# A change to a kernel

A Trainium2 kernel in raw Bass. Each change is traced through the code before it is run; then its result is given, and at the end why.

## The inputs

From the reference program:

~~~python
kernel_name = 'mk_adaln_d2_jaxref_r8_a43de1'
~~~

The reference program's inputs, by name, type and shape:

~~~text
L0_attn_x: float32 [8, 256, 256]
L0_attn_w_qkv: float32 [256, 6144]
L0_attn_w_out: float32 [2048, 256]
L0_ffn_lut: float32 [16]
L0_ffn_gate_idx: int32 [688, 256]
L0_ffn_up_idx: int32 [688, 256]
L0_ffn_down_idx: int32 [256, 688]
L0_c: float32 [8, 256]
L0_wmod: float32 [256, 1536]
L1_attn_Wqkv: float32 [256, 768]
L1_attn_Wproj: float32 [256, 256]
L1_attn_lambda_q1: float32 [8]
L1_attn_lambda_k1: float32 [8]
L1_attn_lambda_q2: float32 [8]
L1_attn_lambda_k2: float32 [8]
L1_ffn_gate_w: float32 [8, 256]
L1_ffn_w1: float32 [8, 352, 256]
L1_ffn_w2: float32 [8, 256, 176]
L1_c: float32 [8, 256]
L1_wmod: float32 [256, 1536]
~~~

## The kernel

This version passes the check below. Parts that the changes do not touch are left out, as marked.

~~~python
from contextlib import ExitStack
import concourse.bass as bass
from concourse import mybir
F32 = mybir.dt.float32
F32R = mybir.dt.float32r
I32 = mybir.dt.int32
ALU = mybir.AluOpType
ACT = mybir.ActivationFunctionType
AX = mybir.AxisListType.X
P = 128
B, T, C = 8, 256, 256
CC = C // P
TT = T // P
# ... lines 14 to 16 left out
FK = -(-INTER // P)
FP = FK * P
H1, D1 = 16, 8
SCALE1 = D1 ** -0.5
LAMBDA_INIT = 0.8 - 0.6 * 2.718281828459045 ** (-0.3)
EPS = 1e-5
# ... lines 23 to 28 stand in the diff
RING = 3
NEG = -(2.0 ** 100)
FLAT_B = 2 * CC * FP + FK * C
# ... lines 32 to 34 left out
def repeat(ap, axis, n):
    ap = ap.unsqueeze(axis)
    shape = list(ap.shape)
    shape[axis] = n
    return ap.broadcast_to(shape)
def program(nc, x_in, c_t0, c_t1, wmod0, wmod1, wqkv0, wout0, lut_b, ffn_idx, w_c, w_vp, lam_v, gatew, w_gu, w_d, out,
            phases=4):
    ctx = ExitStack()
    with ctx:
        def sb(name, shape, dt=F32):
            return ctx.enter_context(nc.sbuf_tensor(name, shape, dt))
        per, ahead = {}, {}
        def sem(name, events=1, head=0):
            made = ctx.enter_context(nc.semaphore(name))
            per[name], ahead[name] = events, head
            names[id(made)] = name
            return made
        def at(s, step, n=0):
            name = names[id(s)]
            return step * per[name] + (n + 1 + ahead[name])
        names = {}
        bank = [ctx.enter_context(nc.psum_tensor(f"bank{i}", [P, 512], F32)) for i in range(8)]
        tr_ps, y_ps = bank[6], bank[7]
# ... lines 58 to 60 left out
        ident = sb("ident", [P, P])
# ... lines 62 to 68 left out
        x_next = sb("x_next", [P, TT, C])
        xn = sb("xn", [P, TT, C])
        x_out = xn
        h_f = sb("h_f", [P, CC, T])
        y_t = sb("y_t", [P, CC, T])
# ... lines 74 to 77 left out
        mhalf = sb("mhalf", [P, 32])
# ... lines 79 to 88 left out
        low_q = sb("low_q", [P, 1])
        low_k = sb("low_k", [P, 1])
        lam_sb = sb("lam_sb", [P, 4, D1])
        lam_p = sb("lam_p", [P, 2, D1])
        lam_e = sb("lam_e", [P, 2])
        nlam = sb("nlam", [P, 1])
# ... lines 95 to 100 stand in the diff
        gw_sb = sb("gw_sb", [P, CC, E1])
        r_max = sb("r_max", [P, TT])
# ... lines 103 to 106 left out
        W = sb("W", [P, 32768], F32R)
        h = sb("h", [P, 2, CC, T], F32R)
        qk = sb("qk", [P, 2, 2, 2, T], F32R)
# ... lines 110 to 112 left out
        mask_r = sb("mask_r", [P, P], F32R)
        ident_r = sb("ident_r", [P, P], F32R)
# ... lines 115 to 122 left out
        WC = W[:, C0:C0 + 8192].rearrange("p (l m c n) -> p l m c n", l=2, m=4, c=CC)
        WVP = W[:, C0 + 8192:C0 + 10240].rearrange("p (l n) -> p l n", l=2)
        WV1 = WVP[:, :, 0:512].rearrange("p l (c n) -> p l c n", c=CC)
        WP1 = WVP[:, :, 512:1024].rearrange("p l (c n) -> p l c n", c=CC)
# ... lines 127 to 130 left out
        WDD = W[:, 0:2 * EK * C].rearrange("p (l n) -> p l n", l=2)
# ... lines 132 to 136 left out
        sg = work[:, 0:512].rearrange("p (s n) -> p s n", s=2)
        guf = work[:, 512:1024].rearrange("p (s n) -> p s n", s=2)
# ... lines 139 to 144 stand in the diff
        r_eq = work[:, 1408:1536].rearrange("p (t e j) -> p t e j", t=TT, e=E1)
        comb_r = qk[0:E1, 0, :, 0, :]
# ... lines 147 to 157 left out
        x_load = sem("x_load", 16, 16)
# ... lines 159 to 166 left out
        h_ok = sem("h_ok")
        y_full = sem("y_full")
        y_ev = sem("y_ev", 1, OFF)
        yt_full = sem("yt_full")
        x_moved = sem("x_moved", 1, OFF)
        gate_ok = sem("gate_ok")
        p_carrier = sem("p_carrier")
        carrier = sem("carrier")
        sp_carrier = sem("sp_carrier")
        dcom2 = sem("dcom2")
# ... lines 177 to 201 left out
        qk_full, qk_hi, qk_lo = sem("qk_full", H0), sem("qk_hi", H0), sem("qk_lo", H0, OFF)
        s_full, s_max, s_exp = sem("s_full", H0), sem("s_max", H0), sem("s_exp", H0, OFF)
        s_rden, s_norm = sem("s_rden", H0), sem("s_norm", H0)
        pt_full, pt_hi, pt_lo = sem("pt_full", H0), sem("pt_hi", H0), sem("pt_lo", H0, OFF)
        o_full, o_hi, o_lo = sem("o_full", H0), sem("o_hi", H0), sem("o_lo", H0, OFF)
        v_full, v_hi, v_lo = sem("v_full", 8), sem("v_hi", 8), sem("v_lo", 8, OFF)
# ... lines 208 to 217 left out
        gu_full, gu_silu, gu_mul = sem("gu_full", FK), sem("gu_silu", FK), sem("gu_mul", FK, OFF)
        gu_hi, gu_lo, down_done = sem("gu_hi", FK), sem("gu_lo", FK, OFF), sem("down_done", FK - 1)
        eg_full, eg_silu, eg_up, eg_mul = sem("eg_full", EK), sem("eg_silu", EK), sem("eg_up", EK), sem("eg_mul", EK, OFF)
        eg_hi, eg_lo, edown = sem("eg_hi", EK), sem("eg_lo", EK, OFF), sem("edown", EK - 1)
        bc_full = sem("bc_full", EK)
        lg_full, lg_max, lg_exp, cb_ok, cbt_full, cb_hi, cb_lo = (
            sem("lg_full"), sem("lg_max"), sem("lg_exp"), sem("cb_ok"), sem("cbt_full"), sem("cb_hi"), sem("cb_lo", 1, OFF))
        dr_chain = sem("dr_chain", 7)
        v1_full, v1_ok = sem("v1_full"), sem("v1_ok", 1, OFF)
        c_full, c_hi, c_ok = sem("c_full", 8), sem("c_hi", 8), sem("c_ok", 8, OFF)
        e_full, e_max, e_exp, e_diff = sem("e_full", H1), sem("e_max", H1), sem("e_exp", H1, OFF), sem("e_diff", H1)
# ... lines 229 to 235 stand in the diff
            sp.sem_inc(x_load, 16)
            x9 = x_in.rearrange("(s t p) c -> s p t c", t=TT, p=P)
            sp.dma_start(x_cur[:, :, :], x9[0]).then_inc(x_first, 16)
            for n in range(N_A):
# ... lines 240 to 245 left out
                if n == RING:
                    sp.dma_start(x_next[:, :, :], x9[1]).then_inc(x_first, 16)
# ... lines 248 to 265 left out
        def _(pool):
# ... lines 267 to 273 left out
            def rstd_stage(s):
                pool.wait_ge(var_ok, at(var_ok, s))
                nc.gpsimd.tensor_tensor(rstd[:, :], ve[:, :], mhalf[:, 0:TT], ALU.pow).then_inc(rstd_ok, 1)
# ... lines 277 to 310 left out
            if phases > 1:
# ... lines 312 to 332 left out
                for b in range(B):
# ... lines 334 to 339 left out
                    if b in (0, 1):
                        for m in (2 * b, 2 * b + 1):
                            for c in range(CC):
                                src = repeat(q[:, m, c].rearrange("p (h d) -> p h d", d=D1), 2, 4)
                                hi = WC[:, 0, m, c].rearrange("p (h r d) -> p h r d", r=4, d=D1)
                                lo = WC[:, 1, m, c].rearrange("p (h r d) -> p h r d", r=4, d=D1)
# ... lines 346 to 360 left out
                        split_flat(n, WGU, k * PIECE, later[k][2], wd_ok)
                    rstd_stage(B + b + 1)
# ... lines 363 to 369 stand in the diff
                            link(nc.gpsimd.affine_select(out=flat[0:E1, 0:EI], in_=flat[0:E1, 0:EI], compare_op=cmp,
                                                         fill=0.0, base=base, pattern=[[sign, EI]],
                                                         channel_multiplier=-sign * I1))
                        link(nc.gpsimd.tensor_copy(sel, flat[0:E1, 0:EI]))
                    if 1 <= b <= 3:
                        lo = (b - 1) * PIECE
                        width = min(PIECE, EK * C - lo)
                        pool.dma_start(raw[:, b % 2, 0:width], w_d[:, lo:lo + width]).then_inc(idx_in, 16)
                        pool.wait_ge(idx_in, 16 * (B + b))
                        link(nc.gpsimd.tensor_copy(WDD[:, 0, lo:lo + width], raw[:, b % 2, 0:width]))
# ... lines 380 to 388 stand in the diff
        @block.scalar
        def _(act):
            act.sem_inc(s_exp, OFF)
            act.sem_inc(e_exp, OFF)
            act.sem_inc(t_ok, OFF)
            act.sem_inc(v1_ok, OFF)
            act.sem_inc(y_ev, OFF)
# ... lines 396 to 399 left out
            for n in range(N_MOD, N_A):
# ... lines 401 to 403 left out
                act.activation(wa(n, 0), slot(n, dim), ACT.Copy,
                               scale=SCALE0 if k < 12 and k % 3 == 0 else 1.0).then_inc(raw_hi, 1)
            def prep(s):
                act.wait_ge(xnt_full, at(xnt_full, s))
                act.wait_ge(mod_cp, at(mod_cp, s))
                for part in (h[:, 0], h_f):
                    for c in range(CC):
# ... lines 411 to 417 stand in the diff
                    last = nc.scalar.activation(y_t[:, c, :], y_ps[:, c * T:(c + 1) * T], ACT.Copy,
                                                scale=gate_now[:, c:c + 1])
                last.then_inc(y_ev, 1)
            prep(0)
            act.wait_ge(lam_ok, 1)
            nc.scalar.activation(lam_e[:, :], lam_e[:, :], ACT.Exp).then_inc(lam_exp, 1)
            with act.Fori(0, B) as b:
                for i in range(H0 + 3):
                    if 3 <= i:
# ... lines 427 to 430 left out
                        nc.scalar.activation(ot[:, n % 4, 0, :], bank[4][:, 0:T], ACT.Copy).then_inc(o_hi, 1)
# ... lines 432 to 458 left out
            if phases > 1:
                for n in range(NB):
                    lo, width = n * PIECE, min(PIECE, FLAT_B - n * PIECE)
                    act.wait_ge(raw2_in[n % RING], 16 * (n // RING + 1))
                    nc.scalar.activation(WB[:, 0, lo:lo + width], raw[:, n % RING, 0:width], ACT.Copy).then_inc(bc_hi, 1)
                with act.Fori(0, B) as b:
                    for k in range(FK + 1):
# ... lines 466 to 468 left out
                        if k == FK - 1:
                            prep(b + B + 1)
                        if k >= 1:
                            act.wait_ge(gu_mul, at(gu_mul, b, k - 1))
                            if k >= 5:
                                act.wait_ge(down_done, at(down_done, b, k - 5))
                            nc.scalar.activation(gu_slot(k - 1, 0), guf[:, (k - 1) % 2, :], ACT.Copy).then_inc(gu_hi, 1)
# ... lines 476 to 514 stand in the diff
                    for t in range(TT):
                        last = nc.scalar.activation(r_e[:, t, :], bank[3][:, t * E1:(t + 1) * E1], ACT.Exp,
                                                    bias=r_max[:, t:t + 1])
                    last.then_inc(lg_exp, 1)
                    for k in range(EK + 1):
# ... lines 520 to 522 left out
                        if k == 0:
                            act.wait_ge(cbt_full, at(cbt_full, b))
                            nc.scalar.activation(comb_r[:, 0], bank[3][0:E1, 0:T], ACT.Copy).then_inc(cb_hi, 1)
                        if k == EK - 1:
                            prep(b + 3 * B + 1)
                        if k >= 1:
                            act.wait_ge(eg_mul, at(eg_mul, b, k - 1))
                            if k >= 5:
                                act.wait_ge(edown, at(edown, b, k - 5))
                            nc.scalar.activation(gu_slot(k - 1, 0), guf[:, (k - 1) % 2, :], ACT.Copy).then_inc(eg_hi, 1)
                    finish(b + 3 * B)
        @block.vector
        def _(dve):
            seq = [0]
            def link(ins):
# ... lines 538 to 544 stand in the diff
                dve.wait_ge(mod_ps, 3 * (l + 1))
                src = bank[l][:, 0:96].rearrange("p (u k b) -> p u b k", u=2, k=6)
# ... lines 547 to 549 left out
            link(nc.vector.tensor_scalar(mod[:, :, 2:4], mod[:, :, 2:4], 1.0, None, ALU.add))
            gt = probs[:, 0].rearrange("p t n -> p (t n)")[:, 0:2 * (STEPS + 2)].rearrange("p (s k) -> p s k", k=2)
            ga = mod[:, :, 4:6]
            link(nc.vector.tensor_scalar(gt, ga, 0.0, 2.0, ALU.is_ge, ALU.mult))
            link(nc.vector.tensor_scalar(gt, gt, -1.0, None, ALU.add))
            link(nc.vector.tensor_tensor(ga, ga, gt, ALU.mult))
# ... lines 556 to 578 left out
            def prep(s, x, waits=True):
                n = [0]
                def step_link(ins):
                    n[0] += 1
                    ins.then_inc(dcom, 1)
                    dve.wait_ge(dcom, s * 2 + n[0])
                nc.vector.tensor_copy(mod_now[:, :], mod[:, s, 0:4]).then_inc(mod_cp, 1)
                for t in range(TT):
                    last = nc.vector.bn_stats(stats[:, t, :], x[:, t, :])
                step_link(last)
                dve.sem_inc(carrier, 1)
                for t in range(TT):
                    last = nc.vector.bn_aggr(mv[:, t, :], stats[:, t, :])
                step_link(last)
                nc.vector.tensor_scalar(ve[:, :], mv[:, :, 1], EPS, None, ALU.add).then_inc(var_ok, 1)
                dve.wait_ge(x_store, at(x_store, s - 2, 15))
                dve.sem_inc(carrier, 1)
                dve.wait_ge(rstd_ok, at(rstd_ok, s))
                for t in range(TT):
                    last = nc.vector.tensor_scalar(xn[:, t, :], x[:, t, :], mv[:, t, 0:1], rstd[:, t:t + 1],
                                                   ALU.subtract, ALU.mult)
                last.then_inc(xn_ok, 1)
            def prep_low(s):
                dve.wait_ge(h_hi, at(h_hi, s))
                nc.vector.tensor_tensor(h[:, 1], h_f[:, :, :], h[:, 0].bitcast(F32), ALU.subtract).then_inc(h_ok, 1)
            def gate(s):
                dve.wait_ge(y_ev, at(y_ev, s - 1))
                nc.vector.tensor_copy(gate_now[:, :], mod[:, s, 4:6]).then_inc(gate_ok, 1)
            def finish(s):
                dve.wait_ge(yt_full, at(yt_full, s))
                nc.vector.tensor_tensor(x_out[:, :, :], x_cur[:, :, :],
                                        tr_ps[:, :].rearrange("p (t n) -> p t n", t=TT), ALU.add).then_inc(dcom2, 1)
                dve.wait_ge(dcom2, at(dcom2, s))
                nc.vector.tensor_copy(x_cur[:, :, :], x_next[:, :, :]).then_inc(x_moved, 1)
# ... lines 613 to 666 left out
            if phases > 1:
                for n in range(NB):
                    lo, width = n * PIECE, min(PIECE, FLAT_B - n * PIECE)
# ... lines 670 to 672 left out
                with dve.Fori(0, B) as b:
                    gate(b + B)
                    for k in range(FK + 1):
                        if k < FK:
                            dve.wait_ge(gu_lo, at(gu_lo, b, k - 2))
                            dve.wait_ge(gu_silu, at(gu_silu, b, k))
                            nc.vector.tensor_tensor(guf[:, k % 2, :], sg[:, k % 2, :], bank[k % 4][:, T:2 * T], ALU.mult
                                                    ).then_inc(gu_mul, 1)
                        if k >= 1:
                            dve.wait_ge(gu_hi, at(gu_hi, b, k - 1))
                            nc.vector.tensor_tensor(gu_slot(k - 1, 1), guf[:, (k - 1) % 2, :],
                                                    gu_slot(k - 1, 0).bitcast(F32), ALU.subtract).then_inc(gu_lo, 1)
                        if k == 2:
                            dve.wait_ge(x_load, at(x_load, b + B - 1, 15))
                            prep(b + B + 1, x_next)
                        if k == FK - 1:
                            pass
# ... lines 690 to 764 stand in the diff
                    gate(b + 3 * B)
                    n = [0]
                    def step_link(ins):
                        ins.then_inc(dr_chain, 1)
                        dve.wait_ge(dr_chain, at(dr_chain, b, n[0]))
                        n[0] += 1
                    dve.wait_ge(lg_full, at(lg_full, b))
                    nc.vector.tensor_reduce(r_max[:, :], bank[3][:, 0:TT * E1].rearrange("p (t e) -> p t e", t=TT), AX,
                                            ALU.max, negate=True).then_inc(lg_max, 1)
                    dve.wait_ge(lg_exp, at(lg_exp, b))
                    ej = repeat(r_e[:, :, :], 2, E1)
# ... lines 776 to 813 left out
        def _(pe):
# ... lines 815 to 825 left out
            def three(ps, w, m, n, first=True, last=True, **kw):
                parts = [(0, 0), (0, 1), (1, 0)]
                for j in range(n):
                    for a, (wp, mp) in enumerate(parts):
                        ins = nc.tensor.matmul(ps, w(j, wp), m(j, mp), start=(first and j == 0 and a == 0),
                                               stop=(last and j == n - 1 and a == 2), **kw)
                return ins
            def prep(s):
                pe.wait_ge(xn_ok, at(xn_ok, s))
                pe.wait_ge(x_moved, at(x_moved, s - 2))
                for c in range(CC):
                    for t in range(TT):
                        last = nc.tensor.transpose(tr_ps[:, c * T + t * P:c * T + (t + 1) * P],
                                                   xn[:, t, c * P:(c + 1) * P], ident[:, :])
                last.then_inc(xnt_full, 1)
            def finish(s):
                pe.wait_ge(y_ev, at(y_ev, s))
                pe.wait_ge(h_hi, at(h_hi, s + 1))
                for t in range(TT):
                    for c in range(CC):
                        last = nc.tensor.transpose(tr_ps[:, t * C + c * P:t * C + (c + 1) * P],
                                                   y_t[:, c, t * P:(t + 1) * P], ident[:, :])
                last.then_inc(yt_full, 1)
# ... lines 849 to 912 left out
            if phases > 1:
                pe.wait_ge(raw2_used, NB)
                with pe.Fori(0, B) as b:
                    pe.wait_ge(h_ok, at(h_ok, b + B))
                    for k in range(FK + 2):
# ... lines 918 to 923 left out
                        if k == FK - 1:
                            prep(b + B + 1)
                        if k >= 2:
                            n = k - 2
                            pe.wait_ge(gu_lo, at(gu_lo, b, n))
                            for c in range(CC):
                                last = three(y_ps[:, c * T:(c + 1) * T], lambda j, a: WD[:, a, n, c * P:(c + 1) * P],
                                             lambda j, a: gu_slot(n, a), 1, first=(n == 0 and c == 0),
                                             last=(n == FK - 1), skip_group_check=True)
                            last.then_inc(y_full if n == FK - 1 else down_done, 1)
# ... lines 934 to 1016 stand in the diff
                    pe.wait_ge(h_ok, at(h_ok, b + 3 * B))
                    pe.wait_ge(cb_lo, at(cb_lo, b - 1))
# ... lines 1019 to 1023 left out
                    def spread(k):
                        pe.wait_ge(eg_mul, at(eg_mul, b, k - 2))
# ... lines 1026 to 1092 left out
~~~

## The check

Each version is built for the chip and then run in the instruction-level simulator with its race detector on. The run must end, and the outputs must be finite and agree with the reference within bounds. A version can fail by a data race, a semaphore race, a deadlock, NaN or inf, wrong values, a read of memory that it has not written, or a refusal by the build. The simulator fills memory that was never written with NaN and refuses most reads of bytes that still belong to an earlier tile. The race detector takes semaphore waits and drains, with what follows from them, as order. Queue order serves between TensorE's matmuls and transposes, except in the row-tile case below; on another engine it does not order a compute instruction's write after an earlier compute instruction's read, whatever the distance. It also counts as data races, when nothing orders them, two engines on one PSUM bank and 32-partition quadrant, reads included; two matmuls from different row tiles of one tiling mode into one bank and quadrant; and two Pool instructions in which different Q7 cores both read or both write the same 16 partitions, the cores being counted from each operand's start partition. A wait on an engine's compute instruction covers its earlier compute instructions. Most reads of SBUF or PSUM bytes last written under another tensor's name are refused, padding included.

## Change 1, to the kernel above

~~~diff
--- before.py
+++ after.py
@@ -23,6 +23,9 @@
 E1, I1 = 8, 176
 EI = E1 * I1
 EK = EI // P
+NARROW_AT = {0: (1, 0), 2: (1, 1), 4: (2, 0), 6: (2, 1), 8: (3, 0), 10: (3, 1)}
+DIFF_AT = 5
+PREP_AT = 11
 STEPS = 4 * B
 OFF = 8
 PIECE = 1024
@@ -95,6 +98,7 @@
         nmax1 = sb("nmax1", [P, 2, TT, 2])
         den1 = sb("den1", [P, 2, TT, 2])
         rall = sb("rall", [P, H1, TT, 2])
+        rall_old = sb("rall_old", [P, H1, TT])
         ratio = sb("ratio", [P, 2, TT])
         ssum = sb("ssum", [P, 32])
         tri = sb("tri", [P, E1, E1])
@@ -139,6 +143,7 @@
         pc = work[:, 0:1536].rearrange("p (s m n) -> p s m n", s=2, m=2)
         v1 = work[:, 1536:2048].rearrange("p (t n) -> p t n", t=TT)
         ptf = raw[:, 2, 0:768].rearrange("p (s n) -> p s n", s=2)
+        square = xn
         dr = pt[:, 0]
         comb = work[:, 1024:1280].rearrange("p (t n) -> p t n", t=TT)
         r_gt = work[:, 1280:1408].rearrange("p (t e j) -> p t e j", t=TT, e=E1)
@@ -229,7 +234,9 @@
         e_rec, e_rat = sem("e_rec", H1), sem("e_rat", H1)
         t_full, t_ok, av_done = sem("t_full", H1), sem("t_ok", H1, OFF), sem("av_done", H1, OFF)
         rms_in, rms_ok, d_ok, dt_full, dr_hi, dr_lo = (sem(n) for n in ("rms_in", "rms_ok", "d_ok", "dt_full", "dr_hi", "dr_lo"))
-        d_chain = sem("d_chain", 3)
+        d_chain, r_moved, d_read = sem("d_chain", 3), sem("r_moved"), sem("d_read", 1, OFF)
+        def narrow_ps(g, m):
+            return tr_ps if (g, m) == (0, 1) else bank[0]
         @block.sync
         def _(sp):
             sp.sem_inc(x_store, 16)
@@ -363,7 +370,10 @@
             if phases > 2:
                 pool.wait_ge(y_full, at(y_full, 2 * B - 1))
                 flat = raw[:, :, :].rearrange("p s n -> p (s n)")
-                for b in range(B):
+                for b in range(B + 1):
+                    if b:
+                        pool.wait_ge(rms_in, at(rms_in, b - 1))
+                        nc.gpsimd.tensor_tensor(ssum[:, :], ssum[:, :], mhalf[:, :], ALU.pow).then_inc(rms_ok, 1)
                     if b == 0:
                         link(nc.gpsimd.memset(flat[0:E1, 0:EI], 1.0))
                         for cmp, base, sign in ((ALU.is_ge, 0, 1), (ALU.is_ge, I1 - 1, -1)):
@@ -380,9 +390,8 @@
                         link(nc.gpsimd.tensor_tensor(WDD[:, 1, lo:lo + width], raw[:, b % 2, 0:width],
                                                      WDD[:, 0, lo:lo + width].bitcast(F32), ALU.subtract))
                         pool.sem_inc(wd_ok, 1)
-                    rstd_stage(2 * B + b + 1)
-                    pool.wait_ge(rms_in, at(rms_in, b))
-                    nc.gpsimd.tensor_tensor(ssum[:, :], ssum[:, :], mhalf[:, :], ALU.pow).then_inc(rms_ok, 1)
+                    if b < B:
+                        rstd_stage(2 * B + b + 1)
             if phases > 3:
                 with pool.Fori(3 * B, 4 * B) as s:
                     rstd_stage(s + 1)
@@ -411,7 +420,7 @@
                         last = nc.scalar.activation(part[:, c, :], tr_ps[:, c * T:(c + 1) * T], ACT.Identity,
                                                     bias=mod_now[:, c:c + 1], scale=mod_now[:, 2 + c:3 + c])
                 last.then_inc(h_hi, 1)
-            def finish(s):
+            def finish(s, y_ps=y_ps):
                 act.wait_ge(y_full, at(y_full, s))
                 act.wait_ge(gate_ok, at(gate_ok, s))
                 for c in range(CC):
@@ -476,39 +485,56 @@
                     finish(b + B)
             if phases > 2:
                 nc.scalar.activation(warm[:, :], mhalf[:, 0:1], ACT.Exp)
-                with act.Fori(0, B) as b:
-                    act.wait_ge(v1_full, at(v1_full, b))
-                    nc.scalar.activation(v1[:, :, :].rearrange("p t n -> p (t n)"), bank[0][:, :], ACT.Copy).then_inc(v1_ok, 1)
-                    def narrow(g, m):
-                        act.wait_ge(c_full, at(c_full, b, 2 * g + m))
-                        nc.scalar.activation(qk[:, m, 0].rearrange("p x n -> p (x n)"), bank[0][:, :], ACT.Copy
-                                             ).then_inc(c_hi, 1)
-                    narrow(0, 0)
-                    narrow(0, 1)
-                    for i in range(H1 + 2):
-                        if i >= 2:
-                            n = i - 2
-                            act.wait_ge(t_full, at(t_full, b, n))
-                            act.wait_ge(av_done, at(av_done, b, n - 2))
-                            nc.scalar.activation(ptf[:, n % 2, :], bank[4][:, 0:384], ACT.Copy).then_inc(t_ok, 1)
-                        if i < H1:
-                            act.wait_ge(e_max, at(e_max, b, i))
-                            for t in range(TT):
-                                keys = (t + 1) * P
-                                ps = bank[(1, 3)[i % 2] if t else (2, 5)[i % 2]]
-                                for m in range(2):
-                                    last = nc.scalar.activation(pc[:, i % 2, m, t * P:t * P + keys],
-                                                                ps[:, m * keys:(m + 1) * keys], ACT.Exp,
-                                                                bias=nmax1[:, i % 2, t, m:m + 1],
-                                                                accum_out=den1[:, i % 2, t, m:m + 1])
-                            last.then_inc(e_exp, 1)
-                        if i % 4 in (1, 2) and i // 4 + 1 < 4:
-                            narrow(i // 4 + 1, i % 4 - 1)
-                        if i == 14:
-                            prep(b + 2 * B + 1)
-                    act.wait_ge(dt_full, at(dt_full, b))
-                    nc.scalar.activation(dr[:, 0].rearrange("p c n -> p (c n)"), bank[4][:, :], ACT.Copy).then_inc(dr_hi, 1)
-                    finish(b + 2 * B)
+                def narrow(b, g, m):
+                    act.wait_ge(c_full, at(c_full, b, 2 * g + m))
+                    nc.scalar.activation(qk[:, m, 0].rearrange("p x n -> p (x n)"), narrow_ps(g, m)[:, :], ACT.Copy
+                                         ).then_inc(c_hi, 1)
+                def head_step(b, i, cur=True, prev=True, following=True):
+                    n = i - 2
+                    if n >= 0 or prev:
+                        act.wait_ge(t_full, at(t_full, b, n))
+                        act.wait_ge(av_done, at(av_done, b, n - 2))
+                        nc.scalar.activation(ptf[:, n % 2, :], bank[4][:, 0:384], ACT.Copy).then_inc(t_ok, 1)
+                    if i == 3 and cur:
+                        act.wait_ge(v1_full, at(v1_full, b))
+                        act.wait_ge(av_done, at(av_done, b - 1, H1 - 1))
+                        nc.scalar.activation(v1[:, :, :].rearrange("p t n -> p (t n)"), tr_ps[:, :], ACT.Copy
+                                             ).then_inc(v1_ok, 1)
+                    if cur:
+                        act.wait_ge(e_max, at(e_max, b, i))
+                        for t in range(TT):
+                            keys = (t + 1) * P
+                            ps = bank[(1, 3)[i % 2] if t else (2, 5)[i % 2]]
+                            for m in range(2):
+                                last = nc.scalar.activation(pc[:, i % 2, m, t * P:t * P + keys],
+                                                            ps[:, m * keys:(m + 1) * keys], ACT.Exp,
+                                                            bias=nmax1[:, i % 2, t, m:m + 1],
+                                                            accum_out=den1[:, i % 2, t, m:m + 1])
+                        last.then_inc(e_exp, 1)
+                    if cur and i in NARROW_AT:
+                        narrow(b, *NARROW_AT[i])
+                    if i == DIFF_AT and prev:
+                        act.wait_ge(dt_full, at(dt_full, b - 1))
+                        nc.scalar.activation(dr[:, 0].rearrange("p c n -> p (c n)"), tr_ps[:, :], ACT.Copy
+                                             ).then_inc(dr_hi, 1)
+                    if i == DIFF_AT + 2 and prev:
+                        finish(b + 2 * B - 1, tr_ps)
+                    if i == PREP_AT + 2 and cur:
+                        prep(b + 2 * B + 1)
+                    if i == PREP_AT + 3 and following:
+                        narrow(b + 1, 0, 0)
+                        narrow(b + 1, 0, 1)
+                narrow(0, 0, 0)
+                narrow(0, 0, 1)
+                for i in range(H1):
+                    head_step(0, i, prev=False)
+                with act.Fori(1, B - 1) as b:
+                    for i in range(H1):
+                        head_step(b, i)
+                for i in range(H1):
+                    head_step(B - 1, i, following=False)
+                for i in range(DIFF_AT + 3):
+                    head_step(B, i, cur=False, following=False)
             if phases > 3:
                 with act.Fori(0, B) as b:
                     act.wait_ge(lg_max, at(lg_max, b))
@@ -538,7 +564,7 @@
                 seq[0] += 1
                 ins.then_inc(dchain, 1)
                 dve.wait_ge(dchain, seq[0])
-            for s_ in (qk_lo, pt_lo, o_lo, v_lo, x_moved, gu_lo, eg_lo, gu_mul, eg_mul, c_ok, cb_lo):
+            for s_ in (qk_lo, pt_lo, o_lo, v_lo, x_moved, d_read, gu_lo, eg_lo, gu_mul, eg_mul, c_ok, cb_lo):
                 dve.sem_inc(s_, OFF)
             link(nc.vector.memset(mod[:, STEPS:, :], 0.0))
             for l in range(2):
@@ -690,75 +716,99 @@
                     prep_low(b + B + 1)
                     finish(b + B)
             if phases > 2:
-                with dve.Fori(0, B) as b:
-                    gate(b + 2 * B)
-                    def narrow(g, m):
-                        dve.wait_ge(c_hi, at(c_hi, b, 2 * g + m))
-                        for x in range(2):
+                def narrow(b, g, m):
+                    dve.wait_ge(c_hi, at(c_hi, b, 2 * g + m))
+                    for x in range(2):
+                        last = nc.vector.scalar_tensor_tensor(
+                            out=v[:, g % 2, m, x, 0:T], in0=qk[:, m, 0, x, :].bitcast(F32),
+                            scalar=(low_q, low_k)[x][:, 0:1], in1=narrow_ps(g, m)[:, x * T:(x + 1) * T],
+                            op0=ALU.mult, op1=ALU.add)
+                    last.then_inc(c_ok, 1)
+                def output(b, stage):
+                    def step_link(ins, n):
+                        ins.then_inc(d_chain, 1)
+                        dve.wait_ge(d_chain, at(d_chain, b, n))
+                    yv = y_t[:, :, :].rearrange("p t (h d) -> p t h d", h=H1)
+                    if stage == 0:
+                        dve.wait_ge(av_done, at(av_done, b, H1 - 1))
+                        r1 = repeat(rall_old[:, :, :].rearrange("p h t -> p t h"), 3, 16)
+                        step_link(nc.vector.tensor_tensor(yv, y_ps[:, :].rearrange("p (t h d) -> p t h d", t=TT, h=H1),
+                                                          r1, ALU.mult), 0)
+                        dve.sem_inc(d_read, 1)
+                        step_link(nc.vector.tensor_tensor(square[:, :, :], y_t[:, :, :], y_t[:, :, :], ALU.mult), 1)
+                        step_link(nc.vector.tensor_reduce(ssum[:, :],
+                                                          square[:, :, :].rearrange("p t (h d) -> p (t h) d", h=H1),
+                                                          AX, ALU.add), 2)
+                        dve.sem_inc(carrier, 1)
+                        cc = (1.0 - LAMBDA_INIT) ** 2
+                        nc.vector.tensor_scalar(ssum[:, :], ssum[:, :], 1.0 / (16 * cc), EPS / cc, ALU.mult, ALU.add
+                                                ).then_inc(rms_in, 1)
+                    else:
+                        dve.wait_ge(rms_ok, at(rms_ok, b))
+                        rr = repeat(ssum[:, :].rearrange("p (t h) -> p t h", t=TT), 3, 16)
+                        nc.vector.tensor_tensor(yv, yv, rr, ALU.mult).then_inc(d_ok, 1)
+                def head_step(b, i, cur=True, prev=True, following=True):
+                    if cur:
+                        dve.wait_ge(e_full, at(e_full, b, i))
+                        for t in range(TT):
+                            keys = (t + 1) * P
+                            ps = bank[(1, 3)[i % 2] if t else (2, 5)[i % 2]]
+                            last = nc.vector.tensor_reduce(nmax1[:, i % 2, t, :],
+                                                           ps[:, 0:2 * keys].rearrange("p (m n) -> p m n", m=2),
+                                                           AX, ALU.max, negate=True)
+                        last.then_inc(e_max, 1)
+                    if cur and i - 1 in NARROW_AT:
+                        narrow(b, *NARROW_AT[i - 1])
+                    if i == 1 and prev:
+                        nc.vector.tensor_copy(rall_old[:, :, :], rall[:, :, :, 0]).then_inc(r_moved, 1)
+                        dve.wait_ge(r_moved, at(r_moved, b - 1))
+                    n = i - 1
+                    if n >= 0 and cur or n < 0 and prev:
+                        dve.wait_ge(e_exp, at(e_exp, b, n))
+                        nc.vector.reciprocal(rall[:, n % H1, :, :], den1[:, n % 2, :, :]).then_inc(e_rec, 1)
+                        dve.wait_ge(e_rec, at(e_rec, b, n))
+                        nc.vector.scalar_tensor_tensor(out=ratio[:, n % 2, :], in0=den1[:, n % 2, :, 0],
+                                                       scalar=nlam[:, 0:1], in1=rall[:, n % H1, :, 1], op0=ALU.mult,
+                                                       op1=ALU.mult).then_inc(e_rat, 1)
+                        dve.wait_ge(e_rat, at(e_rat, b, n))
+                        for t in range(TT):
+                            lo, hi = t * P, t * P + (t + 1) * P
                             last = nc.vector.scalar_tensor_tensor(
-                                out=v[:, g % 2, m, x, 0:T], in0=qk[:, m, 0, x, :].bitcast(F32),
-                                scalar=(low_q, low_k)[x][:, 0:1], in1=bank[0][:, x * T:(x + 1) * T],
-                                op0=ALU.mult, op1=ALU.add)
-                        last.then_inc(c_ok, 1)
-                    narrow(0, 0)
-                    narrow(0, 1)
-                    for i in range(H1 + 1):
-                        if i < H1:
-                            dve.wait_ge(e_full, at(e_full, b, i))
-                            for t in range(TT):
-                                keys = (t + 1) * P
-                                ps = bank[(1, 3)[i % 2] if t else (2, 5)[i % 2]]
-                                last = nc.vector.tensor_reduce(nmax1[:, i % 2, t, :],
-                                                               ps[:, 0:2 * keys].rearrange("p (m n) -> p m n", m=2),
-                                                               AX, ALU.max, negate=True)
-                            last.then_inc(e_max, 1)
-                        if i >= 1:
-                            n = i - 1
-                            dve.wait_ge(e_exp, at(e_exp, b, n))
-                            nc.vector.reciprocal(rall[:, n, :, :], den1[:, n % 2, :, :]).then_inc(e_rec, 1)
-                            dve.wait_ge(e_rec, at(e_rec, b, n))
-                            nc.vector.scalar_tensor_tensor(out=ratio[:, n % 2, :], in0=den1[:, n % 2, :, 0],
-                                                           scalar=nlam[:, 0:1], in1=rall[:, n, :, 1], op0=ALU.mult,
-                                                           op1=ALU.mult).then_inc(e_rat, 1)
-                            dve.wait_ge(e_rat, at(e_rat, b, n))
-                            for t in range(TT):
-                                lo, hi = t * P, t * P + (t + 1) * P
-                                last = nc.vector.scalar_tensor_tensor(
-                                    out=pc[:, n % 2, 0, lo:hi], in0=pc[:, n % 2, 1, lo:hi],
-                                    scalar=ratio[:, n % 2, t:t + 1], in1=pc[:, n % 2, 0, lo:hi], op0=ALU.mult, op1=ALU.add)
-                            last.then_inc(e_diff, 1)
-                        if i % 4 in (1, 2) and i // 4 + 1 < 4:
-                            narrow(i // 4 + 1, i % 4 - 1)
-                        if i == 8:
-                            dve.wait_ge(x_load, at(x_load, b + 2 * B - 1, 15))
-                            prep(b + 2 * B + 1, x_next)
-                        if i == 15:
-                            prep_low(b + 2 * B + 1)
-                    n = [0]
-                    def step_link(ins):
-                        ins.then_inc(d_chain, 1)
-                        dve.wait_ge(d_chain, at(d_chain, b, n[0]))
-                        n[0] += 1
-                    yv = y_t[:, :, :].rearrange("p t (h d) -> p t h d", h=H1)
-                    dve.wait_ge(av_done, at(av_done, b, H1 - 1))
-                    r1 = repeat(rall[:, :, :, 0].rearrange("p h t -> p t h"), 3, 16)
-                    step_link(nc.vector.tensor_tensor(yv, y_ps[:, :].rearrange("p (t h d) -> p t h d", t=TT, h=H1), r1,
-                                                      ALU.mult))
-                    step_link(nc.vector.tensor_tensor(v1[:, :, :], y_t[:, :, :], y_t[:, :, :], ALU.mult))
-                    step_link(nc.vector.tensor_reduce(ssum[:, :], v1[:, :, :].rearrange("p t (h d) -> p (t h) d", h=H1),
-                                                      AX, ALU.add))
-                    dve.sem_inc(carrier, 1)
-                    cc = (1.0 - LAMBDA_INIT) ** 2
-                    nc.vector.tensor_scalar(ssum[:, :], ssum[:, :], 1.0 / (16 * cc), EPS / cc, ALU.mult, ALU.add
-                                            ).then_inc(rms_in, 1)
-                    dve.wait_ge(rms_ok, at(rms_ok, b))
-                    rr = repeat(ssum[:, :].rearrange("p (t h) -> p t h", t=TT), 3, 16)
-                    nc.vector.tensor_tensor(yv, yv, rr, ALU.mult).then_inc(d_ok, 1)
-                    dve.wait_ge(dr_hi, at(dr_hi, b))
-                    nc.vector.tensor_tensor(dr[:, 1].rearrange("p c n -> p (c n)"), bank[4][:, :],
-                                            dr[:, 0].rearrange("p c n -> p (c n)").bitcast(F32), ALU.subtract
-                                            ).then_inc(dr_lo, 1)
-                    finish(b + 2 * B)
+                                out=pc[:, n % 2, 0, lo:hi], in0=pc[:, n % 2, 1, lo:hi],
+                                scalar=ratio[:, n % 2, t:t + 1], in1=pc[:, n % 2, 0, lo:hi], op0=ALU.mult, op1=ALU.add)
+                        last.then_inc(e_diff, 1)
+                    if i == 2 and prev:
+                        gate(b + 2 * B - 1)
+                    if i == 3 and prev:
+                        output(b - 1, 0)
+                    if i == 4 and prev:
+                        output(b - 1, 1)
+                    if i == DIFF_AT + 1 and prev:
+                        dve.wait_ge(dr_hi, at(dr_hi, b - 1))
+                        nc.vector.tensor_tensor(dr[:, 1].rearrange("p c n -> p (c n)"), tr_ps[:, :],
+                                                dr[:, 0].rearrange("p c n -> p (c n)").bitcast(F32), ALU.subtract
+                                                ).then_inc(dr_lo, 1)
+                    if i == DIFF_AT + 4 and prev:
+                        finish(b + 2 * B - 1)
+                    if i == PREP_AT and cur:
+                        dve.wait_ge(x_load, at(x_load, b + 2 * B - 1, 15))
+                        prep(b + 2 * B + 1, x_next)
+                    if i == PREP_AT + 2 and cur:
+                        prep_low(b + 2 * B + 1)
+                    if i == PREP_AT + 3 and following:
+                        narrow(b + 1, 0, 0)
+                        narrow(b + 1, 0, 1)
+                narrow(0, 0, 0)
+                narrow(0, 0, 1)
+                for i in range(H1):
+                    head_step(0, i, prev=False)
+                with dve.Fori(1, B - 1) as b:
+                    for i in range(H1):
+                        head_step(b, i)
+                for i in range(H1):
+                    head_step(B - 1, i, following=False)
+                for i in range(DIFF_AT + 5):
+                    head_step(B, i, cur=False, following=False)
             if phases > 3:
                 link(nc.vector.memset(comb[:, :, :], 0.0))
                 with dve.Fori(0, B) as b:
@@ -934,83 +984,99 @@
                     finish(b + B)
             if phases > 2:
                 pe.wait_ge(wc_ok, 3)
-                with pe.Fori(0, B) as b:
-                    pe.wait_ge(h_ok, at(h_ok, b + 2 * B))
-                    pe.wait_ge(c_ok, at(c_ok, b - 1, 7))
-                    for t in range(TT):
-                        last = three(bank[0][:, t * C:(t + 1) * C], lambda j, a: h[:, a, j, t * P:(t + 1) * P],
-                                     lambda j, a: WV1[:, a, j, :], CC)
-                    last.then_inc(v1_full, 1)
-                    def narrow(g, m):
-                        if g == 0 and m == 0:
+                def narrow(b, g, m):
+                    if g == 0:
+                        pe.wait_ge(h_ok, at(h_ok, b + 2 * B))
+                    pe.wait_ge(c_ok, at(c_ok, b, 2 * g + m - 1 - (g == 0 and m == 1)))
+                    for x in range(2):
+                        last = three(narrow_ps(g, m)[:, x * T:(x + 1) * T],
+                                     lambda j, a: WC[:, a, 2 * m + x, j, g * P:(g + 1) * P],
+                                     lambda j, a: h[:, a, j, :], CC)
+                    last.then_inc(c_full, 1)
+                def head_step(b, i, cur=True, prev=True, following=True):
+                    if cur:
+                        g, lo = i // 4, 32 * (i % 4)
+                        if i % 4 == 0:
+                            pe.wait_ge(c_ok, at(c_ok, b, 2 * g + 1))
+                        pe.wait_ge(e_exp, at(e_exp, b, i - 2))
+                        for t in range(TT):
+                            keys = (t + 1) * P
+                            ps = bank[(1, 3)[i % 2] if t else (2, 5)[i % 2]]
+                            for m in range(2):
+                                nc.tensor.matmul(ps[:, m * keys:(m + 1) * keys],
+                                                 v[lo:lo + 32, g % 2, m, 0, t * P:(t + 1) * P],
+                                                 v[lo:lo + 32, g % 2, m, 1, 0:keys], start=(m == 0), stop=False,
+                                                 skip_group_check=True)
+                        for t in range(TT):
+                            keys = (t + 1) * P
+                            ps = bank[(1, 3)[i % 2] if t else (2, 5)[i % 2]]
+                            masked = ps[:, 0:2 * keys].rearrange("p (m n) -> p m n", m=2)[:, :, keys - P:]
+                            last = nc.tensor.matmul(masked, ident_r[:, :], repeat(mask_r[:, :], 1, 2),
+                                                    start=False, stop=True, skip_group_check=True)
+                        last.then_inc(e_full, 1)
+                    if i == 0 and cur:
+                        pe.wait_ge(c_ok, at(c_ok, b, 1))
+                        for t in range(TT):
+                            last = three(tr_ps[:, t * C:(t + 1) * C], lambda j, a: h[:, a, j, t * P:(t + 1) * P],
+                                         lambda j, a: WV1[:, a, j, :], CC)
+                        last.then_inc(v1_full, 1)
+                    if cur and i in NARROW_AT:
+                        narrow(b, *NARROW_AT[i])
+                    n = i - 2
+                    if n >= 0 and cur or n < 0 and prev:
+                        pe.wait_ge(e_diff, at(e_diff, b, n))
+                        pe.wait_ge(t_ok, at(t_ok, b, n - 1))
+                        for k, lo in enumerate((0, P, 2 * P)):
+                            last = nc.tensor.transpose(bank[4][:, k * P:(k + 1) * P], pc[:, n % 2, 0, lo:lo + P],
+                                                       ident[:, :])
+                        last.then_inc(t_full, 1)
+                    n = i - 3
+                    if n >= 0 and cur or n < 0 and prev:
+                        pe.wait_ge(t_ok, at(t_ok, b, n))
+                        if n == 0:
                             pe.wait_ge(v1_ok, at(v1_ok, b))
-                        else:
-                            pe.wait_ge(c_ok, at(c_ok, b, 2 * g + m - 1))
-                        for x in range(2):
-                            last = three(bank[0][:, x * T:(x + 1) * T],
-                                         lambda j, a: WC[:, a, 2 * m + x, j, g * P:(g + 1) * P],
-                                         lambda j, a: h[:, a, j, :], CC)
-                        last.then_inc(c_full, 1)
-                    narrow(0, 0)
-                    narrow(0, 1)
-                    for i in range(H1 + 3):
-                        if i < H1:
-                            g, lo = i // 4, 32 * (i % 4)
-                            if i % 4 == 0:
-                                pe.wait_ge(c_ok, at(c_ok, b, 2 * g + 1))
-                            pe.wait_ge(e_exp, at(e_exp, b, i - 2))
+                            pe.wait_ge(y_ev, at(y_ev, 2 * B - 1))
+                            pe.wait_ge(d_read, at(d_read, b - 1))
+                        o = n % H1 * 16
+                        nc.tensor.matmul(y_ps[:, o:o + 16], ptf[:, n % 2, 0:P], v1[:, 0, o:o + 16], start=True,
+                                         stop=True)
+                        nc.tensor.matmul(y_ps[:, T + o:T + o + 16], ptf[:, n % 2, P:2 * P], v1[:, 0, o:o + 16],
+                                         start=True, stop=False)
+                        nc.tensor.matmul(y_ps[:, T + o:T + o + 16], ptf[:, n % 2, 2 * P:3 * P], v1[:, 1, o:o + 16],
+                                         start=False, stop=True).then_inc(av_done, 1)
+                    if i == DIFF_AT and prev:
+                        pe.wait_ge(d_ok, at(d_ok, b - 1))
+                        if cur:
+                            pe.wait_ge(v1_ok, at(v1_ok, b))
+                        for c in range(CC):
                             for t in range(TT):
-                                keys = (t + 1) * P
-                                ps = bank[(1, 3)[i % 2] if t else (2, 5)[i % 2]]
-                                for m in range(2):
-                                    nc.tensor.matmul(ps[:, m * keys:(m + 1) * keys],
-                                                     v[lo:lo + 32, g % 2, m, 0, t * P:(t + 1) * P],
-                                                     v[lo:lo + 32, g % 2, m, 1, 0:keys], start=(m == 0), stop=False,
-                                                     skip_group_check=True)
-                            for t in range(TT):
-                                keys = (t + 1) * P
-                                ps = bank[(1, 3)[i % 2] if t else (2, 5)[i % 2]]
-                                masked = ps[:, 0:2 * keys].rearrange("p (m n) -> p m n", m=2)[:, :, keys - P:]
-                                last = nc.tensor.matmul(masked, ident_r[:, :], repeat(mask_r[:, :], 1, 2),
-                                                        start=False, stop=True, skip_group_check=True)
-                            last.then_inc(e_full, 1)
-                        if 2 <= i <= H1 + 1:
-                            n = i - 2
-                            pe.wait_ge(e_diff, at(e_diff, b, n))
-                            pe.wait_ge(t_ok, at(t_ok, b, n - 1))
-                            for k, (q, lo) in enumerate(((0, 0), (1, P), (1, 2 * P))):
-                                last = nc.tensor.transpose(bank[4][:, k * P:(k + 1) * P], pc[:, n % 2, 0, lo:lo + P],
-                                                           ident[:, :])
-                            last.then_inc(t_full, 1)
-                        if i >= 3:
-                            n = i - 3
-                            pe.wait_ge(t_ok, at(t_ok, b, n))
-                            if n == 0:
-                                pe.wait_ge(v1_ok, at(v1_ok, b))
-                                pe.wait_ge(y_ev, at(y_ev, b + 2 * B - 1))
-                            o = n * 16
-                            nc.tensor.matmul(y_ps[:, o:o + 16], ptf[:, n % 2, 0:P], v1[:, 0, o:o + 16], start=True,
-                                             stop=True)
-                            nc.tensor.matmul(y_ps[:, T + o:T + o + 16], ptf[:, n % 2, P:2 * P], v1[:, 0, o:o + 16],
-                                             start=True, stop=False)
-                            nc.tensor.matmul(y_ps[:, T + o:T + o + 16], ptf[:, n % 2, 2 * P:3 * P], v1[:, 1, o:o + 16],
-                                             start=False, stop=True).then_inc(av_done, 1)
-                        if i % 4 in (1, 2) and i // 4 + 1 < 4:
-                            narrow(i // 4 + 1, i % 4 - 1)
-                        if i == 12:
-                            prep(b + 2 * B + 1)
-                    pe.wait_ge(d_ok, at(d_ok, b))
-                    for c in range(CC):
-                        for t in range(TT):
-                            last = nc.tensor.transpose(bank[4][:, c * T + t * P:c * T + (t + 1) * P],
-                                                       y_t[:, t, c * P:(c + 1) * P], ident[:, :])
-                    last.then_inc(dt_full, 1)
-                    pe.wait_ge(dr_lo, at(dr_lo, b))
-                    for c in range(CC):
-                        last = three(y_ps[:, c * T:(c + 1) * T], lambda j, a: WP1[:, a, j, c * P:(c + 1) * P],
-                                     lambda j, a: dr[:, a, j, :], CC)
-                    last.then_inc(y_full, 1)
-                    finish(b + 2 * B)
+                                last = nc.tensor.transpose(tr_ps[:, c * T + t * P:c * T + (t + 1) * P],
+                                                           y_t[:, t, c * P:(c + 1) * P], ident[:, :])
+                        last.then_inc(dt_full, 1)
+                    if i == DIFF_AT + 2 and prev:
+                        pe.wait_ge(dr_lo, at(dr_lo, b - 1))
+                        for c in range(CC):
+                            last = three(tr_ps[:, c * T:(c + 1) * T], lambda j, a: WP1[:, a, j, c * P:(c + 1) * P],
+                                         lambda j, a: dr[:, a, j, :], CC)
+                        last.then_inc(y_full, 1)
+                    if i == DIFF_AT + 3 and prev:
+                        finish(b + 2 * B - 1)
+                    if i == PREP_AT + 1 and cur:
+                        prep(b + 2 * B + 1)
+                    if i == PREP_AT + 3 and following:
+                        narrow(b + 1, 0, 0)
+                        narrow(b + 1, 0, 1)
+                narrow(0, 0, 0)
+                narrow(0, 0, 1)
+                for i in range(H1):
+                    head_step(0, i, prev=False)
+                with pe.Fori(1, B - 1) as b:
+                    for i in range(H1):
+                        head_step(b, i)
+                for i in range(H1):
+                    head_step(B - 1, i, following=False)
+                for i in range(DIFF_AT + 4):
+                    head_step(B, i, cur=False, following=False)
             if phases > 3:
                 pe.wait_ge(wd_ok, NGU + 3)
                 with pe.Fori(0, B) as b:
~~~

### Trace

1. The hunks, in order.
 - Constants: `NARROW_AT`, `DIFF_AT = 5`, `PREP_AT = 11`.
 - New SBUF tensor `rall_old` [P, 16, 2]; `square = xn` takes over the squares from `v1`.
 - Semaphores `r_moved` and `d_read` (head 8); `narrow_ps(0,1)` is `tr_ps`, every other pair `bank[0]`.
 - Pool: the loop becomes `range(B + 1)`, with the rms power for step b-1 at the top and `rstd_stage` guarded by `b < B`.
 - ACT: `finish` takes `y_ps`; phase 3 becomes `head_step` pieces: step 0, `Fori(1, B - 1)`, step B-1, and a tail at b = B with `cur=False`.
 - DVE: `d_read` joins the OFF increments; phase 3 is skewed the same way.
 - PE: the same skew. v1, the difference transposes and the projection move to `tr_ps`.

2. Trip counts. `Fori(3 * B, 4 * B)` elsewhere shows (start, end), so `Fori(1, B - 1)` covers b = 1..6. Step 0, those six, step 7 and the tail b = 8 make eight full steps plus a drain on each of the three engines.

3. `tr_ps` within a middle step b. The PE writes v1 at i=0 after `pe.wait_ge(c_ok, at(c_ok, b, 1))`, which covers the DVE's read of narrow(0,1). ACT reads it at i=3 (`v1_ok`). The difference transposes at i=5 wait for `v1_ok(b)`. The projection at i=7 waits for `dr_lo`, and DVE issues that after `dr_hi`, so both readers are done. `finish` at i=8 waits for `y_ev`. `prep` at i=12 waits `x_moved` at s-2 = b+2B-1, which is the DVE finish at i=9. narrow(b+1,0,1) at i=14 waits for `h_ok`, which follows `h_hi`. No two engines are on the bank unordered.

4. `y_ps` across steps. Does AV of head 0 overwrite results DVE still needs? At n=0 the PE waits `at(d_read, b-1)` = b+8. DVE has added 8 at the start and one after each `output(.,0)` multiply, whose `step_link` wait completes first: 8 + b after output(b-1). The values agree, and the bank is protected.

5. Can that wait cycle? At i=3 DVE needs `e_full(b,3)`, given earlier in PE's i=3, and `av_done(b-1,15)`, which PE gives at i=2 with n=-1. `v1_ok(b)` comes from ACT's i=3, after `t_full(b,1)`, which PE issues before the AV block. There is no cycle in a middle step.

6. `rall_old`. At i=0 DVE writes `rall[:, 15]` (n=-1, -1 % 16 = 15) and waits for `e_rec`. At i=1 the copy is issued before head 0's reciprocal, and `dve.wait_ge(r_moved, at(r_moved, b - 1))` = b holds that write back. `rall_old` is written whole before the read at i=3.

7. `square = xn`. The last readers are PE's transposes at i=12 of step b-1; DVE's `prep_low` at i=13 waits for `h_hi`, which follows `xnt_full`. The outgoing store of the older `x_out` was waited for in `prep` (`x_store` at s-2). The reduce is waited through `d_chain` before `finish` overwrites the tensor at i=9.

8. narrow and `v`. narrow(b+1,0,·) writes `v[:, 0]` at DVE i=14; its readers are heads 8 to 11, and `e_full(b,14)` is past them. `c_ok` for (0,0) and (0,1) is index -1, i.e. all of step b-1's eight. `qk[:, m, 0]` is therefore free too.

9. Pool order: rms(b-1), then rstd(2B+b+1). DVE asks for rms_ok(b-1) at i=4 and rstd_ok(b+2B+1) at i=11 of step b, the same order. The extra trip b=8 serves rms(7) only.

10. The tail, b = 8, `cur=False`, `prev=True`. The PE and DVE guards read `if n >= 0 and cur or n < 0 and prev`, so their head work is n < 0 only. ACT's guard is different: `if n >= 0 or prev:`. With prev true this holds for every i. On steps with cur true that is harmless: step 0 has prev false and skips n < 0, and middle steps take all n. In the tail, ACT runs `range(DIFF_AT + 3)`, i = 0..7, so n = -2..5.

11. Count `t_full`, 16 events per step and no head. PE increments: step 0, i=2..15, 14; steps 1..7, 7 × 16 = 112; the tail, i = 0 and 1, 2. The total is 128. ACT in the tail waits: i=0, `at(t_full, 8, -2)` = 127; i=1, 128; i=2 (n=0), 129. Could PE add one more? At tail i=2, n = i-2 = 0 and `cur` is false, so the transposes are skipped, and every later i likewise. No other printed line increments `t_full`. A stray increment from the left-out phase-4 lines could not arrive either, as the next step shows.

12. Consequence. ACT stops at tail i=2, before its i=5 block, so `dr_hi` for step 7 is never given. DVE stops at i=6 on `dve.wait_ge(dr_hi, at(dr_hi, b - 1))`. PE does the difference transposes at i=5 and stops at i=7 on `dr_lo`. PE's phase 4 comes after that on the same queue, so nothing can release ACT. The wait has no other path and depends on no timing.

13. Remaining places. The first wait to fall short in the tail is the `t_full` one; `av_done(8, -2)`, wanted next to it, would have been met. `gate(b + 2 * B - 1)` at i=2 waits for `y_ev` at b+2B-2, given for b >= 2 at ACT i=7 of the step before, and for b = 1 in ACT's last phase-2 `finish(b + B)`. The DVE read of `ssum` at i=4 reaches its next write through `d_ok`, PE and a later `e_full`. PSUM and SBUF operands on the changed instructions are of legal kinds, and `rall_old` adds 128 bytes per partition.

14. Weighing. The skewed body orders its buffers and banks on the lines traced, so no race is expected in steps 0 to 7. The ACT guard in the tail asks for a 129th `t_full` event where only 128 exist, on every schedule. The forecast is that the kernel hangs in the phase-3 drain.

Verdict before the run: it deadlocks (chance of passing: 3 in 100).

### Result

The version failed with a data race.

~~~text
PsumBankConflict: PSUM bank conflict (core 0): DVE READ(bank6) and the earlier PE WRITE(bank6) both use PSUM bank 6, partitions 0-31, and nothing orders them: the earlier instruction is PE instruction #5798 and engine DVE is only synchronized with PE instructions through #5780.
Prior Instruction I-4342 :  PE Matmult out=[dt.float32@bank6_set:[[512, 128], [1, 256]]] in=[dt.float32r@h_set+256:[[1024, 128], [1, 256]], dt.float32r@W_set+15872:[[32768, 128], [1, 128]]] start_tensor_calc=False stop_tensor_calc=True tile_size=(128, 128) tile_position=(0, 0) 
Current Instruction I-2223 : DVE TensorTensor wait:S[yt_full]>=R[DVE_tmp_2162] out=[dt.float32@xn_set:[[512, 128], [1, 512]]] in=[dt.float32@x_cur_set:[[512, 128], [1, 512]], dt.float32@bank6_set:[[512, 128], [1, 512]]] op=AluOpType.add  update:S[dcom2]++1
~~~

## Trying a fix

The message names a DVE `finish` read of bank 6 (`tr_ps`) and an unordered PE write: `h` as moving operand, `W` weights, columns 0 to 255. That is the last product for x=0 in PE's opening `narrow(0, 0, 1)`. Eighteen matmuls (12 + 6) separate #5780, the last transpose of `finish(2 * B - 1)`, from #5798. `narrow` waits for `h_ok` of 2B, but DVE gives that in `prep_low(b + B + 1)`, before its last phase-2 `finish(b + B)`. `narrow_ps` set this off by moving (0, 1) into `tr_ps`; step 3 covered only middle steps, where `prep` already waits for `x_moved`. The repair needs that wait once, at phase 3's entry. Steps 10 to 12 separately found ACT's tail guard too wide; it needs the guard of PE and DVE.

~~~diff
--- before.py
+++ after.py
@@ -492,5 +492,5 @@
                 def head_step(b, i, cur=True, prev=True, following=True):
                     n = i - 2
-                    if n >= 0 or prev:
+                    if n >= 0 and cur or n < 0 and prev:
                         act.wait_ge(t_full, at(t_full, b, n))
                         act.wait_ge(av_done, at(av_done, b, n - 2))
@@ -985,4 +985,5 @@
             if phases > 2:
                 pe.wait_ge(wc_ok, 3)
+                pe.wait_ge(x_moved, at(x_moved, 2 * B - 1))
                 def narrow(b, g, m):
                     if g == 0:
~~~

`x_moved` reaches 2B + 8 only after DVE's `finish(2 * B - 1)`, whose add has then read `tr_ps`. That finish needs only `yt_full`, which PE gave before the wait, so no cycle arises. The narrowed ACT guard leaves 2 + 7 × 16 + 14 = 128 `t_full` waits against 128 events. The risk is a further fault later in phase 3 or at the entry of phase 4, which the first run never reached; the traced banks and buffers look ordered. Chance of passing: 80 in 100.

The patched version passed the check.

The pass confirms that the two hunks together remove the race and the tail hang; neither was run alone, so the guard rests on the `t_full` count, and the patched version was not run on a chip. It cures the fault and keeps the skew. It orders slightly more than the fault needs: `narrow(0, 0, 0)` on `bank[0]` now waits too, although the wait could stand between the two `narrow` calls. The count of 2B + 8 takes one DVE `finish` per phase-1 step, and those calls stand in left-out lines.

## Why change 1 failed

The rule is that two engines on one bank and quadrant need an order; the Trainium skill's PSUM page says that such an overlap raises `PSUM_COLLISION` and corrupts reads, so a chip is exposed too. Before the change, `narrow` and v1 used `bank[0]`, and phase 3 first wrote `tr_ps` in `prep`, behind `x_moved`. For the tail, a wait for more events than are ever given cannot end.

The trace in hindsight. Step 3 traced `tr_ps` "within a middle step b", and step 14 stretched that to steps 0 to 7. The entry call before the loop was never traced: step 3's `x_moved` wait sits in `prep` at i=12, which for step 0 comes after it. Step 8 read index -1 of `c_ok` as the preceding step's eight events; for b = 0 the value is 8, the head start, and orders nothing. The printed context, `prep_low(b + B + 1)` then `finish(b + B)`, showed that `h_ok` comes before the add.

Steps 10 to 12 recount correctly: 14 + 112 + 2 = 128 `t_full` events, and the tail asks for a 129th. That hang was a second fault in the code, not reached, because the race stopped the version earlier. The patched version's guard `n >= 0 and cur or n < 0 and prev` removes it. Step 14's forecast named the later fault because the earlier one was missed.

To carry over. When a software-pipelined loop moves an instruction onto a PSUM bank that the preceding phase still uses, trace the prologue call separately: evaluate its waits at b = 0 and check that together they cover the other engines' last accesses to the bank, reads and writes, in the phase before.
